# A change to a kernel

A Trainium2 kernel in raw Bass. Each change is traced through the code before it is run; then its result is given, and at the end why.

## The inputs

The reference program's inputs, by name, type and shape:

~~~text
x: float32 [3125, 256]
src: int32 [50000]
dst: int32 [50000]
edge_type_2: int32 [50000]
edge_weight: float32 [50000]
L0_gnn_W_src: float32 [256, 256]
L0_gnn_W_dst: float32 [256, 256]
L0_gnn_att_src: float32 [2, 8, 32]
L0_gnn_att_dst: float32 [2, 8, 32]
L0_gnn_bias: float32 [256]
L0_gnn_ln1_g: float32 [256]
L0_gnn_ln1_b: float32 [256]
L0_gnn_ln2_g: float32 [256]
L0_gnn_ln2_b: float32 [256]
L0_gnn_ffn_W1: float32 [1024, 256]
L0_gnn_ffn_b1: float32 [1024]
L0_gnn_ffn_W2: float32 [256, 1024]
L0_gnn_ffn_b2: float32 [256]
L0_ffn_gate_w: float32 [256, 16]
L0_ffn_gate_b: float32 [16]
L0_ffn_w1: float32 [16, 256, 512]
L0_ffn_b1: float32 [16, 512]
L0_ffn_w2: float32 [16, 512, 256]
L0_ffn_b2: float32 [16, 256]
L0_ffn_gamma: float32 [256]
L0_ffn_beta: float32 [256]
~~~

## The kernel

This version passes the check below. Parts that the changes do not touch are left out, as marked.

~~~python
import concourse.bass as bass
from concourse import mybir
from contextlib import ExitStack
P = 128
N_NODES = 3125
BLOCKS = -(-N_NODES // P)
ROWS = BLOCKS * P
N_EDGES = 50000
EDGE_TILES = -(-N_EDGES // P)
NO_NODE = (BLOCKS + 1) * P
D = 256
KD = D // P
# ... lines 13 to 16 left out
EXPERTS, FE = 16, 512
# ... lines 18 to 27 left out
TURN = 8
TILES = -(-((2 * N_NODES + EXPERTS * (P - 1)) // P) // TURN) * TURN
TILES_AHEAD = TILES + 2
GROUP = 5
GT = GROUP * P
GROUPS = BLOCKS // GROUP
# ... lines 34 to 41 left out
def take(eng, sem, n=1):
    eng.wait_ge(sem, n)
    eng.sem_inc(sem, -n)
class Chain:
    def __init__(self, eng, sem):
        self.eng, self.sem, self.n = eng, sem, 0
# ... lines 48 to 51 left out
    def also(self, ins):
        ins.then_inc(self.sem, 1)
        self.n += 1
    def close(self):
        self.eng.wait_ge(self.sem, self.n)
        self.eng.sem_inc(self.sem, -self.n)
        self.n = 0
# ... lines 59 to 63 left out
def build(nc, a, out, scratch):
    ctx = ExitStack()
    with ctx:
        def sem(name):
            return ctx.enter_context(nc.semaphore(name))
        def sb(name, shape, dt=fp32):
            return ctx.enter_context(nc.sbuf_tensor(name, shape, dt))
        banks = [ctx.enter_context(nc.psum_tensor(f"bank{i}", [P, 512], fp32)) for i in range(8)]
        ident = sb("ident", [P, P])
# ... lines 73 to 78 left out
        def at(off, *dims, dt=fp32):
            n = 1
            for d in dims:
                n *= d
            assert off + n <= ARENA, (off, n)
            v = arena[:, off:off + n]
            if dt != fp32:
                v = v.bitcast(dt)
            if len(dims) == 2:
                v = v.rearrange("p (a b) -> p a b", b=dims[1])
            elif len(dims) == 3:
                v = v.rearrange("p (a b c) -> p a b c", b=dims[1], c=dims[2])
            return v
# ... lines 92 to 106 left out
        mean = at(o, BLOCKS); o += BLOCKS
        rstd = at(o, BLOCKS); o += BLOCKS
# ... lines 109 to 177 left out
        with nc.Block() as block:
# ... lines 179 to 202 left out
            def _(g):
                link = Chain(g, pool_step)
                link.also(g.memset(ident[:, :], 0.0))
# ... lines 206 to 212 left out
                link.also(g.affine_select(out=ident[:, :], in_=ident[:, :], compare_op=ALU.not_equal, fill=1.0,
# ... lines 214 to 220 left out
                link.close()
                g.sem_inc(s_const, 1)
# ... lines 223 to 228 left out
                for i, name in enumerate(("src", "dst", "kind", "weight")):
                    for q in range(SLOT_GROUPS):
                        g.indirect_dma_start(out=raw[i][:, q, :], out_offset=None, in_=a[name],
                                             in_offset=bass.IndirectOffsetOnAxis(ap=slot_tile_i[:, q:q + 1], axis=0)
                                             ).then_inc(s_rec, 16)
            @block.vector
            def _(v):
                link = Chain(v, dve_step)
                v.wait_ge(s_const, 1)
                def block_stats(first, last):
                    for b in range(first, last):
# ... lines 240 to 243 left out
                    rows = slice(first, last)
                    stats_to_scales(v, link, stats[:, rows, :], mean[:, rows], rstd[:, rows], tmp1[:, rows]).then_inc(s_var, 1)
                def normalise(first, last, n):
                    v.wait_ge(s_std, n)
                    link(v.reciprocal(rstd[:, first:last], rstd[:, first:last]))
                    for b in range(first, last):
                        v.tensor_scalar(xb[:, b, :], xb[:, b, :], mean[:, b:b + 1], rstd[:, b:b + 1],
# ... lines 251 to 262 left out
                v.sem_inc(s_attm, 1)
# ... lines 264 to 277 left out
                v.sem_inc(s_vc, 1)
                link(v.tensor_tensor(slot_blk, slot_no, slot_tile, ALU.subtract))
                link(v.tensor_scalar(slot_off, slot_blk, float(P), None, ALU.mult))
                for q in range(SLOT_GROUPS):
                    link.also(v.tensor_scalar(diag[:, q, :], ident[:, :], slot_blk[:, q:q + 1], None, ALU.mult))
                v.wait_ge(dve_step, link.n)
                v.sem_inc(s_diag, 1)
                block_stats(GROUP, BLOCKS)
                link.also(v.tensor_reduce(dmask[:, :], ident[:, :].rearrange("p (s h) -> p s h", h=H), AX, ALU.add))
                link.also(v.tensor_reduce(hsel[:, :], ident[:, :].rearrange("p (s h) -> p h s", h=H), AX, ALU.add))
                link.also(v.tensor_copy(hselT[:, :].rearrange("p (s h) -> p s h", h=H), ident[0:H, 0:H].unsqueeze(1).to_broadcast([H, LOT, H])))
                link.also(v.tensor_copy(wide.rearrange("p m (s h) -> p (m s) h", h=H), ident[:, :].unsqueeze(2).to_broadcast([P, P, H])))
# ... lines 290 to 305 left out
                v.sem_inc(s_rows, 1)
# ... lines 307 to 315 left out
                link.close()
                v.wait_ge(s_rtc, 4)
            @block.scalar
            def _(s):
# ... lines 320 to 328 left out
                s.activation(rstd[:, 0:GROUP], rstd[:, 0:GROUP], ACT.Sqrt).then_inc(s_std, 1)
                turned_copy(0)
                turned_copy(1)
                for b in range(BLOCKS):
                    if b == GROUP - 2:
                        s.wait_ge(s_var, 2)
                        s.activation(rstd[:, GROUP:], rstd[:, GROUP:], ACT.Sqrt).then_inc(s_std, 1)
# ... lines 336 to 340 left out
            def _(pe):
# ... lines 342 to 351 left out
                def turn(b):
# ... lines 353 to 355 left out
                    for k in range(KD):
                        last = pe.transpose(turn_slot(b)[:, k, :], xb[:, b, k * P:(k + 1) * P], ident[:, :])
# ... lines 358 to 376 left out
                for i, rows in enumerate((rsrc, rlocal, rkind, raw[3])):
                    if i >= 2:
                        pe.wait_ge(s_rtc, i - 1)
                    for q in range(SLOT_GROUPS):
                        last = pe.transpose(banks[6 + i % 2][:, q * P:(q + 1) * P], rows[:, q, :], ident[:, :])
# ... lines 382 to 435 left out
        def spread(vec, n=BLOCKS):
            return vec.unsqueeze(1).to_broadcast([P, n, D])
        def of_group(g):
            return slice(g * GROUP, (g + 1) * GROUP)
        def rows_in(sp, g, buf, src):
            return sp.dma_start(buf, src.rearrange("(t p) d -> p t d", p=P)[:, of_group(g), :])
# ... lines 442 to 470 left out
        with nc.Block() as block:
            @block.sync
            def _(sp):
                for n in range(LOTS):
# ... lines 475 to 477 left out
                    sp.dma_start(hotT[:, n % TURNED, :, :].rearrange("p s e -> p (s e)"),
                                 lot_rows.to_broadcast([P, LOT * P])).then_inc(s_turned[n % TURNED], 16)
                    if n == TURNED:
# ... lines 481 to 484 left out
                        for i in range(6):
                            sp.dma_start(vecs[:, i, :], a["vecs"][i:i + 1, :].to_broadcast([P, D])).then_inc(s_vec, 16)
                        rows_in(sp, 0, own_in[0], scratch["xs"]).then_inc(s_nin[0], 16)
                sp.wait_ge(s_sum, (LOTS - RING // 2) * LOT)
                for g in range(EARLY_GROUPS):
                    rows_in(sp, g, xln[:, of_group(g), :], scratch["xln"]).then_inc(s_nin[g], 16)
            @block.gpsimd
            def _(g):
                for n in range(LOTS):
                    for s in range(LOT):
                        if n >= RING and s % 4 == 0:
                            g.wait_ge(s_sum, (n - RING) * LOT + s + 4)
                        g.indirect_dma_start(out=xg[:, n % RING, s, 0:ROW], out_offset=None, in_=scratch["xs"],
                                             in_offset=bass.IndirectOffsetOnAxis(ap=src_at[:, n * LOT + s:n * LOT + s + 1], axis=0)
# ... lines 499 to 502 left out
                for i in range(EARLY_GROUPS):
                    g.tensor_tensor(xln[:, of_group(i), :], xln[:, of_group(i), :], spread(vecs[:, 0, :], GROUP), ALU.add).then_inc(s_biased, 1)
            @block.vector
            def _(v):
# ... lines 507 to 513 left out
                v.tensor_tensor(cends, dmask[:, :].unsqueeze(1).unsqueeze(3).to_broadcast([P, LOTS, LOT, 2]),
                                tkey[:, :, 0:P:P - 1].unsqueeze(2).to_broadcast([P, LOTS, LOT, 2]), ALU.mult).then_inc(s_cend, 1)
# ... lines 516 to 526 left out
                v.sem_inc(s_ready, 1)
                def adder(n):
                    into = numbers(nc, v, blk[0:1, n * LOT:(n + 1) * LOT], BLOCKS - 1)
                    def add(s):
# ... lines 531 to 534 left out
                        sums = acc[:, bass.ds(into[s], 1), :]
                        v.tensor_tensor(sums, sums, banks[2 + j % SUM_BANKS][:, 0:SUMS].unsqueeze(1), ALU.add).then_inc(s_add, 1)
                    return add
                def lot(n, add):
# ... lines 539 to 550 left out
                    link.also(v.tensor_tensor(typed, terms[:, :, :, 1], kind[:, slots].unsqueeze(2).to_broadcast([P, LOT, H]), ALU.mult))
# ... lines 552 to 568 left out
                    v.tensor_tensor(placed, dmask[:, :].unsqueeze(2).to_broadcast([P, LOT, 2]),
                                    ends[:, ::-1].unsqueeze(1).to_broadcast([P, LOT, 2]), ALU.mult).then_inc(s_ends, 1)
# ... lines 571 to 578 left out
                    if n:
# ... lines 580 to 586 left out
                        v.scalar_tensor_tensor(out=faded, in0=lane[0:H, :], scalar=dlane[:, n - 1:n], in1=drop.to_broadcast([H, P]),
# ... lines 588 to 590 left out
                    link.also(v.tensor_tensor(picked_in, banks[0][:, 2 * P:2 * P + 2 * LOT].rearrange("p (s e) -> p e s", e=2),
                                              dmask[:, :].unsqueeze(1).to_broadcast([P, 2, LOT]), ALU.mult))
# ... lines 593 to 602 left out
                    if n:
                        v.wait_ge(s_fade, n)
                        v.wait_ge(s_add, n * LOT)
                        sums = acc[:, bass.ds(first_of[n], 1), 0:ROW].rearrange("p o (h c) -> p (o h) c", c=C + 2)
                        link.also(v.tensor_tensor(sums, sums, fade.unsqueeze(2).to_broadcast([P, H, C + 2]), ALU.mult))
                    v.wait_ge(s_exp, n + 1)
                    v.wait_ge(dve_step, link.n)
                    link(v.tensor_tensor(scaled, heads_of(r, 0, LOT)[:, :, :, C], weight[:, slots].unsqueeze(2).to_broadcast([P, LOT, H]), ALU.mult))
                    next_add = None
                    for q in range(QUADS):
                        rows = heads_of(r, 4 * q, 4 * q + 4)[:, :, :, 0:C]
                        v.tensor_tensor(rows, rows, scaled[:, 4 * q:4 * q + 4, :].unsqueeze(3).to_broadcast([P, 4, H, C]), ALU.mult).then_inc(s_row, 1)
# ... lines 615 to 626 left out
                link.close()
            @block.scalar
            def _(s):
# ... lines 630 to 634 left out
                def onehots(n, q):
                    if n >= HOTS:
                        s.wait_ge(s_sum, (n - HOTS) * LOT + 4 * q + 4)
                    for j in range(4 * q, 4 * q + 4):
                        s.activation(hot[:, n % HOTS, j, :], lane[:, :], ACT.Abs, bias=neglocal[:, n * LOT + j:n * LOT + j + 1]).then_inc(act_step, 1)
                    s.wait_ge(act_step, 4)
                    s.sem_inc(act_step, -4)
                    four = hot[:, n % HOTS, 4 * q:4 * q + 4, :]
                    s.activation(four, four, ACT.Relu, bias=1.0, scale=-1.0).then_inc(s_hot, 1)
                def turned(n, q):
# ... lines 645 to 647 left out
                    s.activation(four, four, ACT.Abs, bias=part[:, :]).then_inc(act_step, 1)
                    s.wait_ge(act_step, 1)
                    s.sem_inc(act_step, -1)
                    s.activation(four, four, ACT.Relu, bias=1.0, scale=-1.0).then_inc(s_hotc, 1)
# ... lines 652 to 685 left out
            def _(pe):
# ... lines 687 to 696 left out
                pe.matmul(banks[6][0:H, 0:LOTS], ident[:, P - 1:P].to_broadcast([P, H]), neglocal[:, LOT - 1:SLOTS:LOT], start=True, stop=True).then_inc(s_ckey, 1)
                def select(n, q, rows):
                    u = n * QUADS + q
                    pe.wait_ge(s_hotc, u + 1)
                    for j in range(4):
                        s = 4 * q + j
                        last = pe.matmul(banks[1][:, s * 3 * H:(s + 1) * 3 * H], hotT[:, n % TURNED, s, :],
                                         dtab[:, bass.ds(rows[s], 1), :], start=True, stop=True)
                    last.then_inc(s_dsel, 1)
                def sums(n, first, last):
                    for s in range(first, last):
# ... lines 708 to 721 left out
                for n in range(LOTS):
# ... lines 723 to 728 left out
                    pe.transpose(banks[0][:, 0:P], top_of.rearrange("p s h -> p (s h)"), ident[:, :]).then_inc(s_at, 1)
# ... lines 730 to 741 left out
                    if n:
                        sums(n - 1, 13, 15)
                        pe.wait_ge(s_faded, n)
                        pe.matmul(banks[7][:, 2 * LOT:2 * LOT + H], faded, ident[0:H, 0:H], start=True, stop=True).then_inc(s_drop, 1)
# ... lines 746 to 749 left out
                    pe.transpose(banks[0][:, P:2 * P], maxima, ident[:, :]).then_inc(s_mt, 1)
# ... lines 751 to 755 left out
        x1 = at(BLOCKS * D, BLOCKS, D)
        o = 3 * BLOCKS * D
        stats = at(o, 3, BLOCKS, 6); o += 3 * BLOCKS * 6
        mean = at(o, 3, BLOCKS); o += 3 * BLOCKS
        rstd = at(o, 3, BLOCKS); o += 3 * BLOCKS
# ... lines 761 to 778 left out
        gamma = neglocal[:, (KD + 1) * EXPERTS:(KD + 1) * EXPERTS + D]
        beta = src_at[:, 0:D].bitcast(fp32)
# ... lines 781 to 808 left out
        with nc.Block() as block:
            @block.sync
            def _(sp):
                for g in range(1, GROUPS):
# ... lines 813 to 815 left out
                    if g == 1:
                        sp.dma_start(x1, a["x"].rearrange("(t p) d -> p t d", p=P)).then_inc(s_x0in, 16)
                    if g >= EARLY_GROUPS:
                        rows_in(sp, g, xln[:, of_group(g), :], scratch["xln"]).then_inc(s_nin[g], 16)
                sp.dma_start(gw, a["gate_w"].rearrange("(k p) n -> p k n", p=P)).then_inc(s_gw, 16)
                sp.dma_start(gb, a["gate_b"].to_broadcast([P, EXPERTS])).then_inc(s_gw, 16)
                sp.dma_start(beta, a["evecs"][1:2, :].to_broadcast([P, D])).then_inc(s_gw, 16)
                sp.dma_start(gamma, a["evecs"][0:1, :].to_broadcast([P, D])).then_inc(s_gw, 16)
                for g in range(GROUPS):
                    sp.wait_ge(s_xn, g + 1)
                    sp.dma_start(scratch["xn"].rearrange("(t p) d -> p t d", p=P)[:, of_group(g), :],
                                 h1[:, of_group(g), :]).then_inc(s_xnst, 16)
                sp.wait_ge(s_xnst, 16 * GROUPS)
            @block.gpsimd
            def _(p):
                link = Chain(p, pool_step)
                def own_part(g):
                    rows = of_group(g)
# ... lines 834 to 836 left out
                    self_weights = wself[:, rows, :].rearrange("p t h -> p (t h)").unsqueeze(2).to_broadcast([P, GROUP * H, C])
                    if g >= EARLY_GROUPS:
                        link.also(p.tensor_tensor(xln[:, rows, :], xln[:, rows, :], spread(vecs[:, 0, :], GROUP), ALU.add))
                    link(p.tensor_tensor(own, loaded, self_weights, ALU.mult))
                    p.tensor_tensor(xln[:, rows, :], xln[:, rows, :], h1[:, rows, :], ALU.add).then_inc(s_own, 1)
                def keep(g):
                    p.wait_ge(s_hs, g + 1)
                    p.wait_ge(s_own, g + 1)
                    p.tensor_tensor(h1[:, of_group(g), :], hs, spread(vecs[:, 5, :], GROUP), ALU.add).then_inc(s_keep, 1)
# ... lines 846 to 848 left out
                for g in range(GROUPS):
# ... lines 850 to 854 left out
                    p.tensor_tensor(x1[:, of_group(g), :], x1[:, of_group(g), :], spread(vecs[:, 4, :], GROUP), ALU.add).then_inc(s_shift, 1)
                link.close()
            @block.scalar
            def _(s):
                def root(g, n, s_var, s_std):
                    if 0 <= g < GROUPS:
                        s.wait_ge(s_var, g + 1)
                        s.activation(rstd[:, n, of_group(g)], rstd[:, n, of_group(g)], ACT.Sqrt).then_inc(s_std, 1)
# ... lines 863 to 877 left out
                for g in range(GROUPS):
                    for f in range(KF):
                        for u in range(2):
                            s.wait_ge(s_up, 2 * (g * KF + f) + u + 1)
                            s.activation(fmid[:, f, u * half:(u + 1) * half], banks[3 + u][:, 0:half], ACT.Gelu,
                                         bias=fb1[:, f:f + 1]).then_inc(s_gelu, 1)
# ... lines 884 to 900 left out
            def _(v):
# ... lines 902 to 907 left out
                link(v.tensor_tensor(wself, by_head[:, :, :, C + 1], none_in.unsqueeze(2).to_broadcast([P, BLOCKS, H]), ALU.add))
                link(v.tensor_tensor(wself, wself, rcount.unsqueeze(2).to_broadcast([P, BLOCKS, H]), ALU.mult))
# ... lines 910 to 912 left out
                v.sem_inc(s_self, 1)
                v.sem_inc(s_downfree, GROUP)
                def scales(g, n, s_var):
                    rows = of_group(g)
                    v.wait_ge(dve_step, link.n)
                    stats_to_scales(v, link, stats[:, n, rows, :], mean[:, n, rows], rstd[:, n, rows], tmp1[:, rows]).then_inc(s_var, 1)
                def one_over(g, n, s_std):
                    v.wait_ge(s_std, g + 1)
                    link(v.reciprocal(rstd[:, n, of_group(g)], rstd[:, n, of_group(g)]))
                def normed(g, n, src, gain, shift, dst):
                    for b in range(g * GROUP, (g + 1) * GROUP):
                        link.also(v.scalar_tensor_tensor(out=src[:, b, 0:D], in0=src[:, b, 0:D], scalar=mean[:, n, b:b + 1], in1=gain,
                                                         op0=ALU.subtract, op1=ALU.mult))
                    for b in range(g * GROUP, (g + 1) * GROUP):
                        v.wait_ge(dve_step, link.n - GROUP + 1)
                        link.also(v.scalar_tensor_tensor(out=dst(b), in0=src[:, b, 0:D], scalar=rstd[:, n, b:b + 1], in1=shift(b),
                                                         op0=ALU.mult, op1=ALU.add))
                    v.wait_ge(dve_step, link.n)
                def attention(g):
                    rows = of_group(g)
                    got = h1[:, rows, :]
                    if g == 0:
                        v.wait_ge(s_nin[0], 32)
                        v.wait_ge(s_biased, EARLY_GROUPS)
                        link(v.tensor_tensor(got.rearrange("p t (h c) -> p (t h) c", c=C),
                                             own_in[0].rearrange("p t (h c) -> p (t h) c", c=C + 2)[:, :, 0:C],
                                             wself[:, rows, :].rearrange("p t h -> p (t h)").unsqueeze(2).to_broadcast([P, GROUP * H, C]), ALU.mult))
                        v.sem_inc(s_own, 1)
# ... lines 941 to 943 left out
                    link(v.tensor_tensor(got.rearrange("p t (h c) -> p t h c", c=C), by_head[:, rows, :, 0:C],
                                         rden[:, rows, :].unsqueeze(3).to_broadcast([P, GROUP, H, C]), ALU.mult))
# ... lines 946 to 949 left out
                def first_norm(g):
# ... lines 951 to 955 left out
                    v.sem_inc(s_hs, 1)
                    v.sem_inc(s_hs_pe, 1)
                def residual(g):
                    v.wait_ge(s_keep, g + 1)
                    for j in range(GROUP):
# ... lines 961 to 963 left out
                        v.sem_inc(s_downfree, 1)
                        link.also(v.bn_stats(stats[:, 1, b, :], xln[:, b, :]))
                    scales(g, 1, s_var2)
                def second_norm(g):
                    one_over(g, 1, s_std2)
                    v.wait_ge(s_shift, g + 1)
                    normed(g, 1, xln, vecs[:, 3, :], lambda b: x1[:, b, :], lambda b: x1[:, b, :])
                    v.sem_inc(s_x1, 1)
                    for b in range(g * GROUP, (g + 1) * GROUP):
                        link.also(v.bn_stats(stats[:, 2, b, :], x1[:, b, :]))
                    scales(g, 2, s_var3)
                def third_norm(g):
                    one_over(g, 2, s_std3)
                    for b in range(g * GROUP, (g + 1) * GROUP):
                        link.also(v.tensor_scalar(h1[:, b, :], x1[:, b, :], mean[:, 2, b:b + 1], rstd[:, 2, b:b + 1], ALU.subtract, ALU.mult))
                    v.wait_ge(dve_step, link.n)
                    v.sem_inc(s_xn, 1)
                def choose(g):
                    if g == 0:
                        v.wait_ge(s_gw, 64)
                    rows = of_group(g)
                    v.wait_ge(s_lg, g + 1)
                    link(v.tensor_tensor(logits[:, rows, :], banks[3 + g][:, 0:GROUP * EXPERTS].rearrange("p (b e) -> p b e", e=EXPERTS),
                                         gb.unsqueeze(1).to_broadcast([P, GROUP, EXPERTS]), ALU.add))
# ... lines 988 to 1010 left out
                link.close()
            @block.tensor
            def _(pe):
                def turn():
                    take(pe, s_hs_pe)
                    for n in range(KD * GROUP):
                        k, j = divmod(n, GROUP)
                        last = pe.transpose(banks[n // 4][:, n % 4 * P:(n % 4 + 1) * P], hs[:, j, k * P:(k + 1) * P], ident[:, :])
                        if n % 4 == 3 or n == KD * GROUP - 1:
                            last.then_inc(s_ft, 1)
                def up():
                    take(pe, s_ftc, 3)
                    turned_in = fturn.rearrange("p (k j) e -> p k (j e)", k=KD)
                    for f in range(KF):
                        for u in range(2):
                            if f >= 1:
                                take(pe, s_gelu)
# ... lines 1028 to 1031 left out
                def down(j):
                    if j == 0:
                        take(pe, s_downfree, GROUP)
                        take(pe, s_gelu, 2)
# ... lines 1036 to 1053 left out
                def gate_turn(g):
                    pe.wait_ge(s_xn, g + 1)
                    for n in range(KD * GROUP):
                        k, j = divmod(n, GROUP)
                        last = pe.transpose(banks[n // 4][:, n % 4 * P:(n % 4 + 1) * P], h1[:, g * GROUP + j, k * P:(k + 1) * P], ident[:, :])
# ... lines 1059 to 1084 left out
        row_in = sb("row_in", [P, TILES], u32)
        row_out = sb("row_out", [P, TILES], u32)
        eb1 = sb("eb1", [P, EXPERTS, KE])
        o = kept_end
        ein = at(o, TURN, D); o += TURN * D
        eturn = at(o, 2, KD, P); o += 2 * KD * P
        ehturn = at(o, 2, KE, P); o += 2 * KE * P
        OUTS = 4
        eout = at(o, OUTS, D); o += OUTS * D
        WBUFS = 4
        w1buf = at(o, WBUFS, KD, FE); o += WBUFS * KD * FE
        rings_end = o
        mixers = at(o, 2 * BLOCKS, P); o += 2 * BLOCKS * P
        late_at = o
        biases = at(late_at, EXPERTS, D)
        assert late_at + EXPERTS * D <= ew_at
        ya = at(kept_end, BLOCKS, D)
        yb = at(o, BLOCKS, D)
        yn = at(o + BLOCKS * D, BLOCKS, D)
        combine_at = o + 2 * BLOCKS * D
        CHUNKS = [(0, 2), (2, GROUP)] + [(g * GROUP, (g + 1) * GROUP) for g in range(1, GROUPS)]
        s_y = [sem(f"expert_rows_loaded{c}") for c in range(len(CHUNKS))]
        s_eps = sem("epsilon_ready")
        whole = N_NODES // P
# ... lines 1109 to 1115 stand in the diff
        s_er = sem("expert_hidden_clipped")
        s_ey = sem("expert_product_ready")
        s_eyc = sem("expert_output_ready")
        s_evicted = sem("expert_product_biased")
        s_eyfree = sem("expert_product_used")
        s_eys = [sem(f"expert_output_stored{j}") for j in range(OUTS)]
        s_eofree = sem("expert_output_free")
        TURNS = TILES // TURN
        HEAD = EXPERTS // TURN
        HOTS = 10
        HCHUNKS = ASSIGN // HOTS
        EH = EXPERTS // 2
        o = rings_end
        hits = at(o, ASSIGN * P // 2, dt=bf16).rearrange("p (j u t) -> p j u t", u=2, t=TILES); o += ASSIGN * P // 2
        hot = at(o, ASSIGN * P // 2, dt=bf16).rearrange("p (j n) -> p j n", n=P)
        chosen = at(o, ASSIGN * EXPERTS // 2, dt=bf16).rearrange("p (e j) -> p e j", j=ASSIGN)
        upto = at(o + ASSIGN * EXPERTS // 2, EXPERTS, ASSIGN)
        carry = at(o + ASSIGN * EXPERTS // 2 * 3, EH * ASSIGN)
# ... lines 1134 to 1155 left out
        nowhere = small(0, TILES)
        column = small(1, TILES)
        recip = small(1, TILES)
        owner = small(1, TILES)
        second = small(1, TILES)
# ... lines 1161 to 1167 left out
        s_bias2 = sem("second_biases_spread")
        s_e2 = sem("second_difference_ready")
        s_e2x = sem("second_exponential_ready")
        s_chosen = sem("choices_ready")
        s_ranks = sem("ranks_ready")
        s_hit = sem("tile_hits_ready")
        s_mark = sem("tile_hits_numbered")
        s_lanes = sem("lane_onehots_ready")
        s_owner = sem("tile_owners_ready")
        s_expert = sem("tile_experts_by_lane")
        s_expert_row = sem("tile_experts_turned")
        s_texp = sem("tile_experts_ready")
        s_rowin = sem("tile_rows_ready")
        s_ew = sem("second_weights_loaded")
        def first_weights(sp, i, j):
            e, = numbers(nc, sp, texp[0:1, bass.ds(i * TURN + j, 1)], EXPERTS - 1)
            sp.dma_start(w1buf[:, j % WBUFS, :, :], a["ew1"].rearrange("e (k p) f -> p e k f", p=P)[:, bass.ds(e, 1), :, :]
                         .rearrange("p e k f -> p (e k) f")).then_inc(s_w1[j % WBUFS], 16)
        def tile_in(g, j):
# ... lines 1187 to 1193 stand in the diff
        rstd = at(o, BLOCKS); o += BLOCKS
        tmp1 = at(o, BLOCKS); o += BLOCKS
        assert o <= ARENA - D
        s_mixers = sem("mixing_matrices_ready")
        s_mixed = sem("expert_rows_mixed")
        s_var9 = sem("ln4_variances_ready")
        s_std9 = sem("ln4_deviations_ready")
        s_sh9 = sem("ln4_shifts_ready")
        s_nr9 = sem("ln4_normalised")
        s_gain9 = sem("ln4_gained")
        s_fin = sem("result_ready")
        s_out = sem("result_stored")
        eps = row_out[:, 0:1].bitcast(fp32)
        PAIRS = (GROUP + 1) // 2
        def mixed(b):
            g, j = divmod(b, GROUP)
            return banks[(PAIRS * g + j // 2) % 8][:, j % 2 * D:(j % 2 + 1) * D]
        with nc.Block() as block:
            @block.sync
            def _(sp):
                sp.dma_start(eb1[:, :, :].rearrange("p e k -> p (e k)"), a["eb1"]).then_inc(s_bias, 16)
                for e in range(EXPERTS):
                    if e == EXPERTS // 2:
# ... lines 1217 to 1225 stand in the diff
                        first_weights(sp, i, j)
                for j in range(WBUFS, TURN):
                    take(sp, s_w1free)
                    first_weights(sp, TURNS - 1, j)
                for j in range(OUTS):
                    sp.wait_ge(s_eys[j], 16 * (TILES // OUTS))
                for c, (first, last) in enumerate(CHUNKS):
                    for n, buf in enumerate((ya, yb)):
                        rows = scratch["y"][n * ROWS:(n + 1) * ROWS, :].rearrange("(t p) d -> p t d", p=P)
                        whole_blocks = slice(first, min(last, whole))
# ... lines 1236 to 1247 stand in the diff
            def _(gp):
                gp.memset(carry, 1.0).then_inc(s_tile, 1)
                gp.iota(nowhere, pattern=[[P, TILES]], base=2 * ROWS, channel_multiplier=1,
                       allow_small_or_imprecise_dtypes=True).then_inc(s_tile, 1)
                gp.tensor_copy(laneb, lane[:, :]).then_inc(s_tile, 1)
                link = Chain(gp, pool_step)
# ... lines 1254 to 1282 stand in the diff
                link.also(v.tensor_copy(topf[:, 0, :], topi[:, :, 0]))
                link.also(v.tensor_copy(topf[:, 1, :], topi[:, :, 1]))
                link.also(v.tensor_scalar(real, part[:, :], float(N_NODES - (BLOCKS - 1) * P), None, ALU.is_lt))
                v.tensor_tensor(mixw[:, 1, :], top[:, :, 1], top[:, :, 0], ALU.subtract).then_inc(s_e2, 1)
                v.wait_ge(dve_step, link.n)
                link(v.tensor_tensor(chosen, lane[:, 0:EXPERTS].unsqueeze(2).to_broadcast([P, EXPERTS, ASSIGN]),
                                     topf.rearrange("p k b -> p (k b)").unsqueeze(1).to_broadcast([P, EXPERTS, ASSIGN]), ALU.is_equal))
                last_block = chosen[:, :, BLOCKS - 1:ASSIGN:BLOCKS]
                v.tensor_scalar(last_block, last_block, real, None, ALU.mult).then_inc(s_chosen, 1)
                for n in range(2):
                    link.also(v.tensor_scalar(spare[:, n:n + 1], part[:, :], float((TILES + n) * P), None, ALU.add))
                v.wait_ge(dve_step, link.n)
                for n in range(2):
                    link.also(v.scalar_tensor_tensor(out=spare[:, n:n + 1], in0=real, scalar=0.0, in1=spare[:, n:n + 1],
                                                     op0=ALU.is_equal, op1=ALU.mult))
                v.wait_ge(s_tile, 3)
                link.also(v.memset(carry.rearrange("p (e j) -> p e j", j=ASSIGN)[:, :, 0:1], 0.0))
                v.wait_ge(dve_step, link.n)
# ... lines 1301 to 1320 left out
                link(v.tensor_tensor(upto, upto, base.unsqueeze(2).to_broadcast([P, EXPERTS, ASSIGN]), ALU.add))
# ... lines 1322 to 1329 left out
                for c in range(HCHUNKS):
                    cols = slice(c * HOTS, (c + 1) * HOTS)
                    v.tensor_tensor(hits[:, cols, 0, :], laneb[:, 0:TILES].unsqueeze(1).to_broadcast([P, HOTS, TILES]),
                                    post[:, cols].unsqueeze(2).to_broadcast([P, HOTS, TILES]), ALU.is_equal).then_inc(s_hit, 1)
                v.wait_ge(s_expert_row, 1)
                link(v.tensor_copy(texp[:, :], banks[1][:, 0:TILES_AHEAD]))
                v.sem_inc(s_texp, 1)
                for j in range(ASSIGN):
                    v.tensor_scalar(hot[:, j, :], laneb, posl[:, j:j + 1], float(j + 1), ALU.is_equal, ALU.mult).then_inc(s_lanes, 1)
                v.wait_ge(s_owner, 1)
                got_column, got_lane = banks[0][:, 0:TILES], banks[0][:, TILES:2 * TILES]
                link.also(v.tensor_scalar(column, got_column, 1.0, None, ALU.max))
                link.also(v.tensor_scalar(second, got_column, BLOCKS + 0.5, -float(ROWS), ALU.is_gt, ALU.mult))
                v.wait_ge(dve_step, link.n - 1)
                link.also(v.reciprocal(recip, column))
                link.also(v.scalar_tensor_tensor(out=nowhere, in0=got_column, scalar=0.0, in1=nowhere, op0=ALU.is_equal, op1=ALU.mult))
                v.wait_ge(dve_step, link.n - 1)
                link(v.tensor_tensor(recip, recip, got_lane, ALU.mult))
                link(v.scalar_tensor_tensor(out=owner, in0=column, scalar=float(P), in1=recip, op0=ALU.mult, op1=ALU.add))
                link(v.scalar_tensor_tensor(out=row_in[:, :], in0=owner, scalar=0.25 - P, in1=second, op0=ALU.add, op1=ALU.add))
                v.sem_inc(s_rowin, 1)
                link.also(v.scalar_tensor_tensor(out=row_out[:, :], in0=owner, scalar=0.25 - P, in1=nowhere, op0=ALU.add, op1=ALU.add))
                v.wait_ge(s_e2x, 1)
                link(v.tensor_scalar(mixw[:, 0, :], mixw[:, 1, :], 1.0, None, ALU.add))
                link(v.reciprocal(mixw[:, 0, :], mixw[:, 0, :]))
# ... lines 1355 to 1360 stand in the diff
                v.wait_ge(s_bias2, 16)
                v.sem_inc(s_eyfree, 2)
# ... lines 1363 to 1380 stand in the diff
                        v.wait_ge(s_mixed, g * GROUP + min((b % GROUP // 2 + 1) * 2, GROUP))
                        link.also(v.bn_stats(stats[:, b, :], mixed(b)))
                    v.wait_ge(dve_step, link.n)
                    st, mn, rs, t = stats[:, rows, :], mean[:, rows], rstd[:, rows], tmp1[:, rows]
                    link.also(v.tensor_tensor(t, st[:, :, 1], st[:, :, 4], ALU.subtract))
                    link.also(v.tensor_tensor(rs, st[:, :, 2], st[:, :, 5], ALU.add))
# ... lines 1387 to 1402 stand in the diff
                s.activation(onesb, ones[:, :], ACT.Copy).then_inc(s_narrow, 1)
                s.activation(from_onb, from_on[:, :], ACT.Copy).then_inc(s_narrow, 1)
                s.wait_ge(s_e2, 1)
                s.activation(mixw[:, 1, :], mixw[:, 1, :], ACT.Exp).then_inc(s_e2x, 1)
                for c in range(HCHUNKS):
                    cols = slice(c * HOTS, (c + 1) * HOTS)
                    s.wait_ge(s_hit, c + 1)
                    s.activation(hits[:, cols, 1, :], hits[:, cols, 0, :], ACT.Copy, scale=part[:, :]).then_inc(s_mark, 1)
                def turned_copy(j):
                    take(s, s_et)
                    s.activation(eturn[:, j % 2, :, :].rearrange("p k n -> p (k n)"), banks[j % 2][:, 0:D], ACT.Copy).then_inc(s_etc, 1)
                def clip(i, j):
                    e, = numbers(nc, s, texp[0:1, bass.ds(i * TURN + j, 1)], EXPERTS - 1)
                    take(s, s_eh)
                    for k in range(KE):
                        s.activation(ehturn[:, j % 2, k, :], banks[2 + j % 2][:, k * P:(k + 1) * P], ACT.Relu,
                                     bias=eb1[:, bass.ds(e, 1), k]).then_inc(s_er, 1)
                def tile(i, j, turn_next=True, clip_next=True):
                    if turn_next:
                        turned_copy(j)
                    if clip_next:
                        clip(i, j + 1)
                s.wait_ge(s_texp, 1)
                s.wait_ge(s_bias, 16)
                turned_copy(0)
                turned_copy(1)
                clip(0, 0)
                with s.Fori(0, TURNS - 1) as i:
                    for j in range(TURN):
                        tile(i, j)
                for j in range(TURN):
                    tile(TURNS - 1, j, j + 2 < TURN, j + 1 < TURN)
                s.wait_ge(s_eps, 1)
                for g in range(GROUPS):
                    rows = of_group(g)
                    s.wait_ge(s_var9, g + 1)
# ... lines 1439 to 1445 stand in the diff
                pe.wait_ge(s_narrow, 2)
                for bank, which in ((4, onesb), (2, from_onb)):
                    for u in range(2):
                        part_of = chosen[:, u * EH:(u + 1) * EH, :].rearrange("p e j -> p (e j)")
                        pe.matmul(banks[bank + u][:, 0:EH * ASSIGN], which, part_of, start=True, stop=True).then_inc(s_ranks, 1)
                pe.wait_ge(s_expert, 1)
                pe.matmul(banks[1][:, 0:P], expert_at.to_broadcast([P, P]), ident[:, :], start=True, stop=True).then_inc(s_expert_row, 1)
                for j in range(ASSIGN):
                    if j % HOTS == 0:
                        pe.wait_ge(s_mark, j // HOTS + 1)
                    pe.wait_ge(s_lanes, j + 1)
                    last = pe.matmul(banks[0][:, 0:2 * TILES], hot[:, j, :], hits[:, j, :, :].rearrange("p u t -> p (u t)"),
                                     start=(j == 0), stop=(j == ASSIGN - 1))
                last.then_inc(s_owner, 1)
                def turn_in(loads, j):
                    pe.wait_ge(s_ein[j % TURN], 16 * loads)
                    for k in range(KD):
                        last = pe.transpose(banks[j % 2][:, k * P:(k + 1) * P], ein[:, j % TURN, k * P:(k + 1) * P], ident[:, :])
# ... lines 1464 to 1470 stand in the diff
                        for k in range(KD):
                            last = pe.matmul(hid[:, f * P:(f + 1) * P], w1buf[:, j % WBUFS, k, f * P:(f + 1) * P],
                                             eturn[:, j % 2, k, :], start=(k == 0), stop=(k == KD - 1))
                    last.then_inc(s_eh, 1)
                def tile(i, j, turn_next=True, first_next=True):
                    if turn_next:
                        turn_in(i + 1 + (j + 2) // TURN, j + 2)
                    if first_next:
                        first_product(i, j + 1)
                    e, = numbers(nc, pe, texp[0:1, bass.ds(i * TURN + j, 1)], EXPERTS - 1)
                    prod = banks[6 + j % 2][:, 0:D]
                    take(pe, s_er, KE)
                    take(pe, s_eyfree)
                    pe.sem_inc(s_w1free, 1)
                    for k in range(KE):
                        last = pe.matmul(prod, ehturn[:, j % 2, k, :], ew2[:, bass.ds(e, 1), k * D:(k + 1) * D],
                                         start=(k == 0), stop=(k == KE - 1))
                    last.then_inc(s_ey, 1)
                pe.wait_ge(s_texp, 1)
                turn_in(1, 0)
                turn_in(1, 1)
                first_product(0, 0)
                pe.wait_ge(s_ew, 16 * EXPERTS)
                for i in range(HEAD):
                    for j in range(TURN):
                        tile(i, j)
                with pe.Fori(HEAD, TURNS - 1) as i:
                    for j in range(TURN):
                        tile(i, j)
                for j in range(TURN):
                    tile(TURNS - 1, j, j + 2 < TURN, j + 1 < TURN)
                pe.wait_ge(s_mixers, 2)
                for b in range(BLOCKS):
                    g = b // GROUP
                    c, = [c for c, (first, last) in enumerate(CHUNKS) if first <= b < last]
                    pe.wait_ge(s_y[c], 16 * (2 if c < len(CHUNKS) - 1 else 4))
# ... lines 1507 to 1515 stand in the diff
    import concourse.bacc as bacc
    from concourse import mybir
    from concourse.bass_utils import run_bass_kernel_spmd as run
    g = {k: np.asarray(v) for k, v in inputs.items()}
    tiles = lambda v, fill: np.pad(v, (0, EDGE_TILES * P - N_EDGES), constant_values=fill).reshape(EDGE_TILES, P)
    arrays = {
        "x": np.pad(g["x"], ((0, ROWS - N_NODES), (0, 0))),
        "W_srcT": np.pad(g["L0_gnn_W_src"].T.reshape(D, H, C), ((0, 0), (0, 0), (0, 2))).reshape(D, ROW), "W_src": g["L0_gnn_W_src"], "W_dst": g["L0_gnn_W_dst"],
        "att": np.concatenate([g["L0_gnn_att_src"].reshape(T, D), g["L0_gnn_att_dst"].reshape(T, D)]).T,
        "src": tiles(g["src"], 0), "dst": tiles(g["dst"], NO_NODE),
        "kind": tiles(g["edge_type_2"], 0), "weight": tiles(g["edge_weight"], 0),
    }
    arrays.update({
        "vecs": np.stack([g["L0_gnn_" + k] for k in ("bias", "ln1_g", "ln1_b", "ln2_g", "ln2_b", "ffn_b2")]),
        "ffn_W1T": g["L0_gnn_ffn_W1"].T, "ffn_W2T": g["L0_gnn_ffn_W2"].T, "ffn_b1": g["L0_gnn_ffn_b1"].reshape(KF, P).T,
        "gate_w": g["L0_ffn_gate_w"], "gate_b": g["L0_ffn_gate_b"].reshape(1, EXPERTS),
        "ew1": g["L0_ffn_w1"], "ew2": g["L0_ffn_w2"], "ebias": g["L0_ffn_b2"], "eb1": g["L0_ffn_b1"].reshape(EXPERTS * KE, P).T,
# ... lines 1533 to 1538 left out
    scratch = {k: nc.dram_tensor(k + "_t", s, f32, kind="Internal").ap() for k, s in
               {"xs": (ROWS, ROW), "xln": (ROWS, D),
                "xn": (ROWS, D), "slots": (SLOT_GROUPS * P, P), "y": (2 * ROWS + TILES * P, D)}.items()}
# ... lines 1542 to 1545 left out
~~~

## The check

Each version is built for the chip and then run in the instruction-level simulator with its race detector on. The run must end, and the outputs must be finite and agree with the reference within bounds. A version can fail by a data race, a semaphore race, a deadlock, NaN or inf, wrong values, a read of memory that it has not written, or a refusal by the build. The simulator fills memory that was never written with NaN and refuses most reads of bytes that still belong to an earlier tile.

## Change 1, to the kernel above

~~~diff
--- before.py
+++ after.py
@@ -1109,7 +1109,7 @@
         s_w1 = [sem(f"first_weights_loaded{j}") for j in range(WBUFS)]
         s_w1free = sem("first_weights_used")
         s_ein = [sem(f"expert_tile_loaded{j}") for j in range(TURN)]
-        s_einfree = sem("expert_tile_used")
+        s_einturned = sem("expert_tile_turned_and_copied")
         s_et = sem("expert_tile_turned")
         s_etc = sem("expert_turned_copied")
         s_eh = sem("expert_hidden_ready")
@@ -1187,7 +1187,6 @@
             g.indirect_dma_start(out=ein[:, j % TURN, :], out_offset=None, in_=scratch["xn"],
                                  in_offset=bass.IndirectOffsetOnAxis(ap=row_in[:, j:j + 1], axis=0)
                                  ).then_inc(s_ein[j % TURN], 16)
-        xn = at(0, BLOCKS, D)
         o = combine_at
         stats = at(o, BLOCKS, 6); o += BLOCKS * 6
         mean = at(o, BLOCKS); o += BLOCKS
@@ -1217,9 +1216,9 @@
                         sp.wait_ge(s_texp, 1)
                         for j in range(WBUFS):
                             first_weights(sp, 0, j)
-                        sp.dma_start(biases.rearrange("p e d -> p (e d)"), a["ebias"].rearrange("(a e) d -> a (e d)", a=1)
-                                     .to_broadcast([P, EXPERTS * D])).then_inc(s_bias2, 16)
                     sp.dma_start(ew2[:, e, :].rearrange("p (k f) -> p k f", k=KE), a["ew2"][e].rearrange("(k p) f -> p k f", p=P)).then_inc(s_ew, 16)
+                sp.dma_start(biases.rearrange("p e d -> p (e d)"), a["ebias"].rearrange("(a e) d -> a (e d)", a=1)
+                             .to_broadcast([P, EXPERTS * D])).then_inc(s_bias2, 16)
                 with sp.Fori(0, TURNS - 1) as i:
                     for j in range(WBUFS, TURN + WBUFS):
                         take(sp, s_w1free)
@@ -1236,12 +1235,12 @@
                         sp.dma_start(buf[:, whole_blocks, :], rows[:, whole_blocks, :]).then_inc(s_y[c], 16)
                         if last > whole:
                             sp.dma_start(buf[0:N_NODES - whole * P, whole, :], rows[0:N_NODES - whole * P, whole, :]).then_inc(s_y[c], 16)
-                stores = [(g * GROUP, (g + 1) * GROUP, g + 1) for g in range(GROUPS - 1)]
-                stores += [(BLOCKS - GROUP, BLOCKS - GROUP + 2, GROUPS + 1), (BLOCKS - GROUP + 2, whole, GROUPS + GROUP - 2)]
-                for first, last, done in stores:
-                    sp.wait_ge(s_fin, done)
+                stores = [(g * GROUP, (g + 1) * GROUP) for g in range(GROUPS - 1)]
+                stores += [(BLOCKS - GROUP, BLOCKS - GROUP + 2), (BLOCKS - GROUP + 2, whole)]
+                for first, last in stores:
+                    sp.wait_ge(s_fin, last)
                     sp.dma_start(out[first * P:last * P, :].rearrange("(t p) d -> p t d", p=P), yn[:, first:last, :]).then_inc(s_out, 16)
-                sp.wait_ge(s_fin, GROUPS + GROUP - 1)
+                sp.wait_ge(s_fin, BLOCKS)
                 sp.dma_start(out[whole * P:, :], yn[0:N_NODES - whole * P, whole, :]).then_inc(s_out, 16)
                 sp.wait_ge(s_out, 16 * (len(stores) + 1))
             @block.gpsimd
@@ -1254,29 +1253,26 @@
                 gp.wait_ge(s_rowin, 1)
                 for j in range(TURN):
                     tile_in(gp, j)
-                for g in range(GROUPS):
-                    rows = of_group(g)
-                    link(gp.tensor_tensor(x1[:, rows, :], x1[:, rows, :], spread(beta, GROUP), ALU.add))
-                link.close()
                 def tile_out(j):
                     gp.indirect_dma_start(out=scratch["y"], out_offset=bass.IndirectOffsetOnAxis(ap=row_out[:, j:j + 1], axis=0),
                                          in_=eout[:, j % OUTS, :], in_offset=None).then_inc(s_eys[j % OUTS], 16)
                 for j in range(TILES):
-                    if j + TURN < TILES:
-                        take(gp, s_einfree)
-                        tile_in(gp, j + TURN)
                     if j >= 2:
                         gp.wait_ge(s_eys[(j - 2) % OUTS], 16 * ((j - 2) // OUTS + 1))
                         gp.sem_inc(s_eofree, 1)
                     take(gp, s_eyc)
                     tile_out(j)
+                    if j + TURN < TILES:
+                        tile_in(gp, j + TURN)
+                    if TURN <= j < TURN + BLOCKS:
+                        link.also(gp.tensor_tensor(x1[:, j - TURN, :], x1[:, j - TURN, :], beta, ALU.add))
+                link.close()
                 for j in range(TILES - 2, TILES):
                     gp.wait_ge(s_eys[j % OUTS], 16 * (j // OUTS + 1))
                 gp.memset(eps, EPS).then_inc(s_eps, 1)
-                for g in range(GROUPS):
-                    for b in range(g * GROUP, (g + 1) * GROUP):
-                        gp.wait_ge(s_nr9, b + 1)
-                        gp.tensor_tensor(yn[:, b, :], yn[:, b, :], gamma, ALU.mult).then_inc(s_gain9, 1)
+                for b in range(BLOCKS):
+                    gp.wait_ge(s_gain9, b + 1)
+                    gp.tensor_tensor(yn[:, b, :], yn[:, b, :], x1[:, b, :], ALU.add).then_inc(s_fin, 1)
             @block.vector
             def _(v):
                 link = Chain(v, dve_step)
@@ -1355,6 +1351,7 @@
                 link(v.tensor_tensor(mixw[:, 1, :], mixw[:, 1, :], mixw[:, 0, :], ALU.mult))
                 link.close()
                 v.sem_inc(s_eofree, OUTS)
+                v.wait_ge(s_ein[TURN - 1], 16)
                 for n in range(2):
                     v.tensor_tensor(mixers[:, n * BLOCKS:(n + 1) * BLOCKS, :], ident[:, :].unsqueeze(1).to_broadcast([P, BLOCKS, P]),
                                     mixw[:, n, :].unsqueeze(2).to_broadcast([P, BLOCKS, P]), ALU.mult).then_inc(s_mixers, 1)
@@ -1363,18 +1360,20 @@
                 with v.Fori(0, TURNS) as i:
                     for j in range(TURN):
                         e, = numbers(nc, v, texp[0:1, bass.ds(i * TURN + j, 1)], EXPERTS - 1)
+                        take(v, s_einturned)
+                        rows = ein[:, j, :].unsqueeze(1)
+                        v.tensor_tensor(rows, rows, biases[:, bass.ds(e, 1), :], ALU.add).then_inc(s_evicted, 1)
+                        take(v, s_evicted)
                         take(v, s_eofree)
                         take(v, s_ey)
-                        v.tensor_tensor(eout[:, j % OUTS, :].unsqueeze(1), banks[6 + j % 2][:, 0:D].unsqueeze(1),
-                                        biases[:, bass.ds(e, 1), :], ALU.add).then_inc(s_evicted, 1)
+                        v.tensor_tensor(eout[:, j % OUTS, :], banks[6 + j % 2][:, 0:D], ein[:, j, :], ALU.add).then_inc(s_evicted, 1)
                         take(v, s_evicted)
                         v.sem_inc(s_eyc, 1)
                         v.sem_inc(s_eyfree, 1)
                 link = Chain(v, dve_step)
-                def finish(g):
-                    rows = of_group(g)
-                    v.wait_ge(s_gain9, GROUP * (g + 1))
-                    v.tensor_tensor(yn[:, rows, :], yn[:, rows, :], x1[:, rows, :], ALU.add).then_inc(s_fin, 1)
+                def gained(b):
+                    v.wait_ge(s_nr9, b - b % GROUP + min((b % GROUP // 2 + 1) * 2, GROUP))
+                    v.tensor_tensor(yn[:, b, :], mixed(b), gamma, ALU.mult).then_inc(s_gain9, 1)
                 for g in range(GROUPS):
                     rows = of_group(g)
                     for b in range(g * GROUP, (g + 1) * GROUP):
@@ -1387,16 +1386,17 @@
                     link(v.tensor_tensor(mn, st[:, :, 1], st[:, :, 4], ALU.add))
                     link(v.tensor_tensor(t, t, t, ALU.mult))
                     v.scalar_tensor_tensor(out=rs, in0=t, scalar=D / 4, in1=rs, op0=ALU.mult, op1=ALU.add).then_inc(s_var9, 1)
-                    if g >= 2:
-                        finish(g - 2)
+                    if g:
+                        gained((g - 1) * GROUP)
                     v.wait_ge(s_std9, g + 1)
                     link(v.reciprocal(rstd[:, rows], rstd[:, rows]))
                     v.scalar_tensor_tensor(out=mean[:, rows], in0=mean[:, rows], scalar=-0.5, in1=rstd[:, rows],
                                            op0=ALU.mult, op1=ALU.mult).then_inc(s_sh9, 1)
-                finish(GROUPS - 2)
+                    if g:
+                        for b in range((g - 1) * GROUP + 1, g * GROUP):
+                            gained(b)
                 for b in range((GROUPS - 1) * GROUP, BLOCKS):
-                    v.wait_ge(s_gain9, b + 1)
-                    v.tensor_tensor(yn[:, b, :], yn[:, b, :], x1[:, b, :], ALU.add).then_inc(s_fin, 1)
+                    gained(b)
                 link.close()
             @block.scalar
             def _(s):
@@ -1439,7 +1439,7 @@
                     s.activation(rstd[:, rows], rstd[:, rows], ACT.Sqrt, bias=eps, scale=1.0 / D).then_inc(s_std9, 1)
                     s.wait_ge(s_sh9, g + 1)
                     for b in range(g * GROUP, (g + 1) * GROUP):
-                        s.activation(yn[:, b, :], mixed(b), ACT.Identity, bias=mean[:, b:b + 1], scale=rstd[:, b:b + 1]).then_inc(s_nr9, 1)
+                        s.activation(mixed(b), mixed(b), ACT.Identity, bias=mean[:, b:b + 1], scale=rstd[:, b:b + 1]).then_inc(s_nr9, 1)
             @block.tensor
             def _(pe):
                 pe.wait_ge(s_chosen, 1)
@@ -1464,7 +1464,7 @@
                     last.then_inc(s_et, 1)
                 def first_product(i, j):
                     take(pe, s_etc)
-                    pe.sem_inc(s_einfree, 1)
+                    pe.sem_inc(s_einturned, 1)
                     take(pe, s_w1[j % WBUFS], 16)
                     hid = banks[2 + j % 2][:, :]
                     for f in range(KE):
@@ -1507,9 +1507,8 @@
                     pair = PAIRS * g + b % GROUP // 2
                     if pair >= 8:
                         was, at_pair = divmod(pair - 8, PAIRS)
-                        pe.wait_ge(s_nr9, was * GROUP + min(2 * at_pair + 2, GROUP))
-                    pe.matmul(mixed(b), ident[:, :], xn[:, b, :], start=True, stop=False)
-                    pe.matmul(mixed(b), mixers[:, b, :], ya[:, b, :], start=False, stop=False)
+                        pe.wait_ge(s_gain9, was * GROUP + min(2 * at_pair + 2, GROUP))
+                    pe.matmul(mixed(b), mixers[:, b, :], ya[:, b, :], start=True, stop=False)
                     pe.matmul(mixed(b), mixers[:, BLOCKS + b, :], yb[:, b, :], start=False, stop=True).then_inc(s_mixed, 1)
 def kernel(**inputs):
     import numpy as np
~~~

### Trace

1. Hunks in order:
 - `s_einfree` becomes `s_einturned`.
 - The alias `xn` at arena offset 0 goes.
 - The `biases` load moves behind all `ew2` loads.
 - Stores wait on `s_fin` counts by block.
 - Pool: `tile_in` moves behind `take(gp, s_eyc)`, the `x1 += beta` adds are spread over j = 8..32, and the final add on `yn` moves here.
 - Vector: a new wait on `s_ein[7]`; `ein` gets the bias in place, then `eout = product + ein`; `gained` replaces `finish`.
 - Scalar normalises `mixed(b)` in PSUM.
 - PE: increments `s_einturned`, waits on `s_gain9`, and loses the identity matmul.

2. Algebra. The removed matmul added `xn` once per node. Now each expert row carries product + bias + `ein`, where `ein` is gathered from `scratch["xn"]`, which was stored from `h1`. The mixers hold `1/(1+e)` and `e/(1+e)`, which sum to 1, so `xn` enters the mix once. That `xn = at(0, ...)` is `h1` rests on a left-out line; the shapes and `third_norm` agree with it.

3. Is `ein` loaded and read by PE before Vector writes it? PE waits `s_ein`, transposes and raises `s_et`. Scalar copies and raises `s_etc`. PE's `take(pe, s_etc)` precedes `pe.sem_inc(s_einturned, 1)`, and Vector takes that before the write. The transposes, the last PE readers of that slot, are complete by then. `first_product` runs once per tile: (0,0), then j+1 from each tile but the last. That gives 64 increments (TILES = 64) against 64 takes.

4. Same-engine read after write: the skill page on VectorE says its drain does not make this safe. Here `.then_inc(s_evicted, 1)` and `take(v, s_evicted)` stand between the bias add and the `eout` add. The second increment comes after the first is consumed, so the two cannot be confused.

5. Reload of `ein`. For j = 0, Pool takes `s_eyc`, which Vector raises after its second `take(v, s_evicted)`, then issues `tile_in(gp, 8)` into slot 0. For j = 55 it loads tile 63; later trips load none. Every reader of the slot is finished by then, PE through `s_einturned`.

6. Can the later reload starve PE? At tile n PE runs `turn_in` for n+2, whose load is issued after Vector finishes n-6, six tiles earlier. `s_eofree` starts at 4 and Pool adds 62, for 64 takes; Vector's trip 4 needs the increment Pool makes at j = 2, which needs only tile 0 stored. `s_eyfree` starts at 2 as before. No cycle.

7. `v.wait_ge(s_ein[TURN - 1], 16)`: Pool issues that load after `s_rowin`, which Vector raised earlier. The second load of slot 7 follows Vector's own trip 7, so only the first load's 16 increments can meet this wait.

8. `biases` starts at `late_at`, exactly where `hot` ends: 3200 + 3200 columns for `hits` and `hot` equal the mixers' 50·128 = 6400. The load still stands behind `sp.wait_ge(s_texp, 1)`, only later in SP order, and Vector still does `v.wait_ge(s_bias2, 16)` before its loop. `yb` overwrites `biases`, but SP first waits all `s_eys` to 256, which follows every Vector trip. The same wait covers `ya` over `ein`.

9. `x1` adds: j from 8 to 32 gives blocks 0..24, each once, and `link.close()` waits for all before the final adds. No other engine in this block touches `x1` until Pool's own final add.

10. PSUM groups: the first matmul for a block is now `mixers ... start=True`, the second `start=False`. Two blocks share a bank; the second block's start clears bank bits, but the first group has already ended, so nothing accumulates afterwards. Good by the skill's PSUM page, which says only bits are cleared.

11. Bank collisions. `bn_stats` waits for the whole pair by `s_mixed`. Scalar writes `mixed(b)` only after `s_sh9`, behind Vector's wait on every `bn_stats` of the group. `gained(b)` waits `s_nr9`: b = 0 needs 2, b = 4 needs 5, b = 22 needs 24, b = 24 needs 25. So Scalar has left that bank. While Vector reads group g's banks, Scalar is on group g-1; six consecutive pairs are distinct modulo 8. In-place fp32 PSUM for Scalar is allowed, and `gained` has one PSUM input and one SBUF input.

12. Does PE overwrite a bank too early? Pair 8 (b = 14) waits `s_gain9` ≥ 2, pair 9 ≥ 4, pair 10 ≥ 5, pair 11 ≥ 7, pair 14 ≥ 12. Each equals the last block of pair p-8, and `gained` runs in block order on one engine. Since `gained` is the last reader, the old `s_nr9` wait is properly replaced.

13. Does that gate deadlock? Vector at g = 1 performs `gained(0)`, then 1..4, so `s_gain9` is 5 before g = 2 needs b = 14. Before g = 3 it is 10 (needs 7); before g = 4 it is 15 (needs 12). `gained((g - 1) * GROUP)` waits on Scalar's group g-1, already released by the previous trip's `s_sh9`.

14. Output: Pool waits `s_gain9` ≥ b+1, adds, raises `s_fin`. Stores wait 5, 10, 15, 20, 22, 24, then 25, matching the `last` block. `gamma` was loaded in an earlier block behind `v.wait_ge(s_gw, 64)`.

15. Unwritten bytes: block 24 of `ya` and `yb` is loaded on 53 partitions only. The rest holds what it held, at the same offsets: `ya` block 24 lies at columns 6144..6400, inside `w1buf` (4608..8704), loaded with weights. What lies under that part of `yb` depends on left-out offsets, but the change moves nothing there.

16. Weighing: no fault found. The riskiest access is Scalar's and Vector's new PSUM traffic on `mixed(b)` against PE's reuse of the bank, closed by `pe.wait_ge(s_gain9, ...)` together with the pair-wise `s_nr9` wait. The in-place write to `ein` is closed by `take(v, s_einturned)`. The forecast is a pass.

Verdict before the run: it passes the check (chance of passing: 88 in 100).

### Result

The version passed the check. It also gave the right result on a Trainium2 chip.

## Why change 1 passed

A near version failed with a data race:

~~~text
PsumBankConflict: PSUM bank conflict (core 0): DVE READ(bank0) and the earlier Activation WRITE(bank0) both use PSUM bank 0, partitions 0-31, and nothing orders them: the earlier instruction is Activation instruction #1295 and engine DVE is only synchronized with Activation instructions through #1294.
Prior Instruction I-19430 : ACT Activation out=[dt.float32@bank0_set+256:[[512, 128], [1, 256]]] in=[dt.float32@bank0_set+256:[[512, 128], [1, 256]], dt.float32@arena_set+40855:[[48500, 128], [1, 1]], dt.float32@arena_set+40880:[[48500, 128], [1, 1]], 0] func=ActivationFunctionType.Identity  update:S[ln4_normalised]++1
[cut]
~~~

From that version to this one:

~~~diff
--- before.py
+++ after.py
@@ -1373,5 +1373,5 @@
                 link = Chain(v, dve_step)
                 def gained(b):
-                    v.wait_ge(s_nr9, b + 1)
+                    v.wait_ge(s_nr9, b - b % GROUP + min((b % GROUP // 2 + 1) * 2, GROUP))
                     v.tensor_tensor(yn[:, b, :], mixed(b), gamma, ALU.mult).then_inc(s_gain9, 1)
                 for g in range(GROUPS):
~~~

The easiest place to break was the PSUM bank that two blocks share. `mixed(b)` puts blocks 0 and 1 of a group in the two halves of one bank, and Scalar now normalises in place there with `s.activation(mixed(b), mixed(b), ACT.Identity, ...)`, while `gained` reads the same bank on Vector. The skill's PSUM page gives the rule: two engines may not use one bank and quadrant at once, even at disjoint columns.

The line that keeps it is `v.wait_ge(s_nr9, b - b % GROUP + min((b % GROUP // 2 + 1) * 2, GROUP))`. For b = 0 it waits for 2, so Scalar's write of block 1 is finished before Vector reads block 0.

The near version had `v.wait_ge(s_nr9, b + 1)`, which for b = 0 waits for 1. Its message shows just that: the Activation write I-19430 goes to bank 0 at offset 256, the odd half, updating `ln4_normalised`, and Vector is synchronised only through the Activation instruction before it. The Vector read is most likely `gained(0)`; the printed part names only its bank and partitions.

The reverse side, PE reusing the bank, is held by `pe.wait_ge(s_gain9, was * GROUP + min(2 * at_pair + 2, GROUP))`.

The trace in hindsight. The forecast was right. Step 11 decided it: it recounts the pair-wise waits (b = 0 needs 2, b = 4 needs 5, b = 22 needs 24, b = 24 needs 25), and the near version's `b + 1` falls one short of these at b = 0 and b = 22, as at every first block of a two-block bank, while at b = 4 and b = 24 it gives the same count. Step 12's thresholds (2, 4, 5, 7, 12) and step 13's supply of 5, 10, 15 recount correctly, as do the 64 takes of steps 3 and 6. Step 2 rested on a left-out line for `h1` at offset 0, and step 15 left the bytes under `yb` open; the passing run settles both for the simulator, and the right result on the chip agrees.

To carry over. When a change makes one engine write in place in a PSUM bank that holds two blocks and another engine read it, check that the reader waits for every write to that bank, not only for its own block's.
